# A change to a kernel

A Trainium2 kernel in raw Bass. Each change is traced through the code before it is run; then its result is given, and at the end why.

## The inputs

From the reference program:

~~~python
kernel_name = 'mk_adj_preln_d1_adj_r2_b8da49'
_drawn_inputs = setup_inputs
def setup_inputs(seed: int=0):
    np.random.seed(seed)
    _w = jnp.asarray
    def _rec_inputs():
        import jax
        import jax.numpy as jnp
        _gk = jax.random.key(seed)
        x = 7.22e-05 + 1 * jax.random.normal(jax.random.fold_in(_gk, 1), (32, 256, 1024), jnp.float32)
        _w = (1.0 + jnp.arange(256, dtype=jnp.float32)) ** (-0.5)
        _w = _w / _w.mean()
        _pij = jnp.clip(0.0078125 * _w[:, None] * _w[None, :], 0.0, 1.0)
        _a = jax.random.uniform(jax.random.fold_in(_gk, 2), (256, 256)) < _pij
        _a = jnp.logical_or(_a, jnp.swapaxes(_a, -1, -2))
        _a = jnp.logical_or(_a, jnp.eye(256, dtype=bool))
        _af = _a.astype(jnp.float32)
        _af = _af * jax.random.uniform(jax.random.fold_in(_gk, 3), (256, 256), jnp.float32, 0.05, 0.0885215)
        adj = _af
        return (x, adj)
    x, adj = _rec_inputs()
    def _L0_gnn_setup():
        import jax, jax.numpy as jnp
        import numpy as np
        B, S, N = (8, 256, 1024)
        HID = 256
        K = 8
        def _construct_adj(x, k):
            Bn, Sn, Nn = x.shape
            fv = x.mean(axis=1)
            nf = fv / jnp.linalg.norm(fv, axis=1, keepdims=True)
            sim = nf[:, :, None] * nf[:, None, :]
            kk = min(k, Nn - 1)
            _, idx = jax.lax.top_k(sim, kk + 1)
            idx = idx[..., 1:]
            b_ix = jnp.arange(Bn)[:, None, None]
            r_ix = jnp.arange(Nn)[None, :, None]
            adj = jnp.zeros((Bn, Nn, Nn), x.dtype).at[b_ix, r_ix, idx].set(1.0)
            adj = jnp.maximum(adj, jnp.swapaxes(adj, 1, 2))
            d = jnp.arange(Nn)
            adj = adj.at[:, d, d].set(1.0)
            return adj
        def _gc(x, adj, W, b):
            deg = adj.sum(axis=2, keepdims=True)
            deg = jnp.where(deg == 0, jnp.ones_like(deg), deg)
            h = x @ W.T + b
            return jnp.einsum('bij,bjh->bih', adj / deg, h)
        key = jax.random.key(seed)
        k0, k1, k2 = jax.random.split(key, 3)
        x = jax.random.normal(k0, (B, S, N), jnp.float32)
        W1 = jax.random.normal(k1, (HID, S), jnp.float32) * 0.02
        b1 = jnp.zeros((HID,), jnp.float32)
        W2 = jax.random.normal(k2, (S, HID), jnp.float32) * 0.02
        b2 = jnp.zeros((S,), jnp.float32)
        return {'x': x, 'W1': W1, 'b1': b1, 'W2': W2, 'b2': b2}
    _L0_gnn_all = _L0_gnn_setup()
    _L0_gnn_in = {k: v for k, v in _L0_gnn_all.items() if k in ('b1', 'b2')}
    del _L0_gnn_all
    return {'x': x, 'adj': adj, 'L0_gnn_b1': _L0_gnn_in['b1'], 'L0_gnn_b2': _L0_gnn_in['b2']}
def setup_inputs(seed=0):
    import zlib
    import numpy as np
    out = dict(_drawn_inputs(seed))
    spreads = {'L0_gnn_b1': (0.0, 0.555), 'L0_gnn_b2': (0.0, 0.1)}
    factors = {}
    for name, (base, spread) in spreads.items():
        noise = np.random.default_rng([zlib.crc32(name.encode()), seed]).standard_normal(out[name].shape)
        drawn = base * np.exp(spread * noise) if base else spread * noise
        out[name] = jnp.asarray(drawn.astype(out[name].dtype))
    for name, factor in factors.items():
        out[name] = (out[name] * factor).astype(out[name].dtype)
    return out
~~~

## The kernel

This version passes the check below. Parts that the changes do not touch are left out, as marked.

~~~python
import concourse.bass as bass
from concourse import mybir
from concourse.alu_op_type import AluOpType as ALU
from contextlib import ExitStack
ACT = mybir.ActivationFunctionType
AX = mybir.AxisListType
F32 = mybir.dt.float32
F16 = mybir.dt.float16
BF16 = mybir.dt.bfloat16
U32 = mybir.dt.uint32
B, S, N = 32, 256, 1024
P = 128
KC = S // P
HALF = 512
NH = N // HALF
TOPK = 8
NC = 8
NU = TOPK
U0 = 1
DEG = float(TOPK + 1)
EPS = 1e-5
BIG = 2.0 ** 100
PAD = 8
TK = 9
LANES = 32
PARTS = 3
GB = P // LANES
SIZES = (4,) * 8
NG = len(SIZES)
FIRST = [sum(SIZES[:g]) for g in range(NG)]
GROUP = [g for g in range(NG) for _ in range(SIZES[g])]
LANE = [n - FIRST[GROUP[n]] for n in range(B)]
NX, NHL, NHF = 12, 10, 3
RB = 8
RG = 3
HMAX = 32.0
TINY = 2.0 ** -40
ROOM = 2.0 ** 14
CLASS_WANT = (1, -2, 0, -3)
UMARK = 16.0
def node_class_constants():
# ... lines 42 to 65 left out
    base[:, 32:64] = np.tile(const, GB)
# ... lines 67 to 69 left out
C_BASE = C_PICK + 64
C_ISU = C_BASE + 96
C_MINE = C_ISU + GB
C_ALL = C_MINE + GB
def gnn_kernel(nc, x, adj_t, bias1, bias1_row, bias2_row, consts, out):
    x_v = x.rearrange("b (k p) n -> b p k n", p=P)
    out_v = out.rearrange("b (k p) n -> b p k n", p=P)
    with ExitStack() as ctx:
        def sb(name, shape, dt=F32):
            return ctx.enter_context(nc.sbuf_tensor(name, shape, dt))
        def sem(name):
            return ctx.enter_context(nc.semaphore(name))
# ... lines 82 to 144 left out
        ps = [ctx.enter_context(nc.psum_tensor(f"ps{i}", [P, KC, HALF], F32)) for i in range(3)]
        pf = ctx.enter_context(nc.psum_tensor("pf", [P, HALF], F32))
        pm = ctx.enter_context(nc.psum_tensor("pm", [P, HALF], F32))
# ... lines 148 to 151 left out
        def scal(i):
            return sc[:, i:i + 1]
# ... lines 154 to 179 left out
        n_ready = sem("n_ready")
        nd_ready = sem("nd_ready")
        rdeg_ready = sem("rdeg_ready")
        gathered = sem("gathered")
# ... lines 184 to 188 left out
        wq1_ready = sem("wq1_ready")
        v1_ready = sem("v1_ready")
        row_ps = sem("row_ps")
        row_x = sem("row_x")
        row_a = sem("row_a")
        row_t = sem("row_t")
# ... lines 195 to 205 left out
        l1_ps = sem("l1_ps")
        hi2_ready = sem("hi2_ready")
        lo2_ready = sem("lo2_ready")
        l2_ps = sem("l2_ps")
        done = sem("done")
        def batches(g):
            return range(FIRST[g], FIRST[g] + SIZES[g])
        def is_group(g):
            return 0 <= g < NG
        def is_batch(n):
            return 0 <= n < B
        def ends(g):
            if g < 0:
                return 0
            return FIRST[g] + SIZES[g] if g < NG else B
        def front(g, q):
            if g + 1 >= NG:
                return None
            n = max(ends(g + 1) - 1, 0) + q
            stop = max(ends(g + 2) - 1, 0) if g + 2 < NG else B
            return n if n < stop else None
        def unit(g, i):
            of = NH * SIZES[g]
            layer, u = (1, i) if i < of else (2, i - of)
            return layer, FIRST[g] + u // NH, u % NH
        def units(g, q):
            return [unit(g, i) for i in range(q * SIZES[g], (q + 1) * SIZES[g])] if is_group(g) else []
        def place(layer, n, half):
            g = GROUP[n]
            return 2 * NH * FIRST[g] + (layer - 1) * NH * SIZES[g] + NH * LANE[n] + half
        def unit_of_place(i):
            g = max(k for k in range(NG) if 2 * NH * FIRST[k] <= i)
            return unit(g, i - 2 * NH * FIRST[g])
        def hold(dve, s, value, column):
            dve.wait_ge(s, value)
            dve.memset(spare[:, column:column + 1], 0.0)
        block = ctx.enter_context(nc.Block())
        @block.sync
        def _(sp):
            def load(n):
                for k in range(KC):
                    sp.dma_start(xs[:, n % NX, k], x_v[n, :, k]).then_inc(x_in[n % NX][k], 16)
            load(0)
            for dst, src in ((wt[:], adj_t.rearrange("(k p) o -> p k o", p=P)), (cs[:], consts),
                             (b1[:], bias1), (b1r[:], bias1_row.to_broadcast([P, S])),
                             (b2r[:], bias2_row.to_broadcast([P, S]))):
                sp.dma_start(dst, src).then_inc(loaded, 16)
            for n in range(1, NX):
                load(n)
            for n in range(B):
                sp.wait_ge(done, NH * (n + 1))
                sp.dma_start(out_v[n], xs[:, n % NX]).then_inc(stored[n % NX], 16)
                if n >= 1 and n - 1 + NX < B:
                    sp.wait_ge(stored[(n - 1) % NX], 16 * ((n - 1) // NX + 1))
                    load(n - 1 + NX)
            for n in range(B - NX, B):
                sp.wait_ge(stored[n % NX], 16 * (n // NX + 1))
        @block.tensor
        def _(pe):
            pe.wait_ge(const_ready, 5)
            pe.wait_ge(wabs, 1)
            for k in range(KC):
                last = pe.matmul(pm_r, ones[:], wa[:, k], start=(k == 0), stop=(k == KC - 1))
            last.then_inc(wsum, 1)
            def main(layer, n, half):
                slot, cols = n % NHL, slice(half * HALF, (half + 1) * HALF)
                i = place(layer, n, half)
                if i >= 3:
                    was, m, h = unit_of_place(i - 3)
                    pe.wait_ge(lo2_ready if was == 1 else done, NH * m + h + 1)
                if layer == 1:
                    pe.wait_ge(lo_ready, KC * (n + 1))
                else:
                    pe.wait_ge(lo2_ready, NH * n + half + 1)
                    if half == 0:
                        pe.wait_ge(yu_put, n + 1)
                if i == 0:
                    pe.wait_ge(w_ready, 1)
                for m in range(KC):
                    o = slice(m * P, (m + 1) * P)
                    for k in range(KC):
                        for w, part in ((wh, 0), (wh, 1), (wl, 0)):
                            pe.matmul(ps[i % 3][:, m], w[:, k, o], hl[:, slot, part, k, cols],
                                      start=(k == 0 and w is wh and part == 0), stop=False)
            def rows(layer, n, half):
                g, cols = GROUP[n], slice(half * HALF, (half + 1) * HALF)
                i = place(layer, n, half)
                if half == 0:
                    pe.wait_ge(l1w_ready if layer == 1 else l2w_ready, GB * g + LANE[n] + 1)
                if half == 0 and n == FIRST[g]:
                    pe.wait_ge(onehot_ready, g + 1)
                w = (l1w if layer == 1 else l2w)[:, LANE[n]]
                for m in range(KC):
                    last = pe.matmul(ps[i % 3][:, m], w[:, m * P:(m + 1) * P], onehot[:, g % 2, cols],
                                     start=False, stop=True)
                last.then_inc(l1_ps if layer == 1 else l2_ps, 1)
            def means(g, half):
                cols = slice(half * HALF, (half + 1) * HALF)
                pe.wait_ge(lo_ready, KC * ends(g))
                if NH * g + half > 0:
                    pe.wait_ge(fv_copied, NH * g + half)
                for k in range(KC):
                    for part in range(2):
                        for n in batches(g):
                            o = slice(LANE[n] * LANES, (LANE[n] + 1) * LANES)
                            last = pe.matmul(pf[o, :], ones_h[:, 0:LANES], hl[:, n % NHL, part, k, cols],
                                             start=(k == 0 and part == 0), stop=(k == KC - 1 and part == 1))
                last.then_inc(fv_ready, 1)
            def class_sizes(g):
                pe.wait_ge(cr_ready, 2 * (g + 1))
                if g > 0:
                    pe.wait_ge(row_x, 2 * g)
                    pe.wait_ge(v1_ready, KC * g)
                pe.matmul(pm_n, ones_h[:], cr[:], start=True, stop=True).then_inc(n_ready, 1)
            def plain_rows(g):
                pe.wait_ge(q1r_ready, g + 1)
                pe.wait_ge(nd_ready, g + 1)
                for k in range(KC):
                    last = pe.matmul(pm_r, q1r[:, k].rearrange("p b c -> p (b c)"), wt[:, k],
                                     start=(k == 0), stop=(k == KC - 1))
                last.then_inc(row_ps, 1)
            def times_q1(g):
                pe.wait_ge(q1_ready, 4 * (g + 1))
                pe.wait_ge(row_x, 2 * g + 1)
                for m in range(KC):
                    for k in range(KC):
                        last = pe.matmul(pm_q[:, m], wt[:, k, m * P:(m + 1) * P], q1[:, k],
                                         start=(k == 0), stop=(k == KC - 1))
                last.then_inc(wq1_ready, 1)
            def times_q2(g):
                pe.wait_ge(q2_ready, KC * (g + 1))
                pe.wait_ge(v1_ready, KC * (g + 1))
                for k in range(KC):
                    last = pe.matmul(pm_r, q2[:, k].rearrange("p b c -> p (b c)"), wt[:, k],
                                     start=(k == 0), stop=(k == KC - 1))
                last.then_inc(row_ps, 1)
            for g in range(-2, NG):
                for i, u in enumerate(units(g, 0)):
                    main(*u)
                    rows(*u)
                    if i == 0:
                        times_q1(g)
                if is_group(g + 1):
                    means(g + 1, 0)
                if not is_group(g) and is_group(g + 1):
                    means(g + 1, 1)
                for i, u in enumerate(units(g, 1)):
                    main(*u)
                    rows(*u)
                    if i == 1 and is_group(g + 1):
                        means(g + 1, 1)
                third = units(g, 2)
                for u in third[:2]:
                    main(*u)
                if is_group(g):
                    times_q2(g)
                for u in third[2:3]:
                    main(*u)
                for u in third[:3]:
                    rows(*u)
                for u in third[3:]:
                    main(*u)
                    rows(*u)
                fourth = units(g, 3)
                for u in fourth[:1]:
                    main(*u)
                    rows(*u)
                if is_group(g + 1):
                    class_sizes(g + 1)
                for u in fourth[1:2]:
                    main(*u)
                    rows(*u)
                for u in fourth[2:3]:
                    main(*u)
                    rows(*u)
                if is_group(g + 1):
                    plain_rows(g + 1)
                for u in fourth[3:]:
                    main(*u)
                    rows(*u)
        @block.scalar
        def _(act):
            act.wait_ge(const_ready, 5)
            act.activation(spare[:, 6:7], eps[:], ACT.Sqrt)
            act.wait_ge(loaded, 16 * 5)
            act.activation(wa, wt[:], ACT.Abs).then_inc(wabs, 1)
            def prepare():
                act.wait_ge(scale_ready, 1)
                act.activation(wh[:], wt[:], ACT.Copy, scale=scal(S_)).then_inc(w_hi, 1)
            def root(n):
                if not is_batch(n):
                    return
                act.wait_ge(mv_done, KC * (n + 1))
                act.activation(std[:, n % RB], mv[:, n % RB, :, 1], ACT.Sqrt, bias=eps[:]
                               ).then_inc(std_ready, 1)
            def h_chunk(n, k):
                c = KC * n + k
                if k == 0:
                    act.wait_ge(coef_ready, n + 1)
                if c == NHF - 1:
                    act.wait_ge(wsum, 1)
                if c >= NHF:
                    act.wait_ge(lo_ready, c - NHF + 1)
                act.activation(hf[:, c % NHF], xs[:, n % NX, k], ACT.Relu, bias=nbias[:, n % RB, k:k + 1],
                               scale=rstd[:, n % RB, k:k + 1],
                               accum_out=s_all[:, GROUP[n] % RG, LANE[n], k:k + 1]).then_inc(h_ready, 1)
            def h_hi(n, k):
                c = KC * n + k
                act.wait_ge(h_ready, c + 1)
                if n >= NHL:
                    act.wait_ge(l2_ps, NH * (n - NHL + 1))
                act.activation(hl[:, n % NHL, 0, k], hf[:, c % NHF], ACT.Copy).then_inc(hi_ready, 1)
            def means_copy(g, half):
                act.wait_ge(fv_ready, NH * g + half + 1)
                if half == 0 and g > 0:
                    act.wait_ge(topk, TK * g)
                act.activation(fv[:, half * HALF:(half + 1) * HALF], pf[:], ACT.Copy).then_inc(fv_copied, 1)
            def y_hi(n, half):
                i, g = place(1, n, half), GROUP[n]
                act.wait_ge(l1_ps, NH * n + half + 1)
                for m in range(KC):
                    last = act.activation(hl[:, n % NHL, 0, m, half * HALF:(half + 1) * HALF], ps[i % 3][:, m],
                                          ACT.Relu, accum_out=acc[:, g % 2, half, m, LANE[n]:LANE[n] + 1])
                last.then_inc(hi2_ready, 1)
            def class_values(g):
                act.wait_ge(wq1_ready, g + 1)
                if g > 1:
                    act.wait_ge(q2_ready, KC * (g - 1))
                for m in range(KC):
                    act.activation(v1[:, g % 2, m], pm_q[:, m], ACT.Relu, bias=b1[:, m:m + 1]
                                   ).then_inc(v1_ready, 1)
            def split_rows(r):
                act.wait_ge(row_x, r + 1)
                act.activation(ra[:], rx[:], ACT.Copy).then_inc(row_a, 1)
                act.wait_ge(row_t, r + 1)
                act.activation(rb[:], rt[:], ACT.Copy).then_inc(row_b, 1)
            def make_h(n, k):
                if n is not None:
                    h_chunk(n, k)
                    h_hi(n, k)
            for g in range(-2, NG):
                for q in range(4):
                    n = front(g, q)
                    us = units(g, q) if q < 2 else []
                    if q == 0 and g == -2:
                        root(0)
                    if q == 1 and is_group(g + 1):
                        means_copy(g + 1, 0)
                    make_h(n, 0)
                    for u in us[0:1]:
                        y_hi(*u[1:])
                    if q == 0 and is_group(g):
                        class_values(g)
                    make_h(n, 1)
                    if q == 2 and is_group(g):
                        split_rows(2 * g + 1)
                    for u in us[1:2]:
                        y_hi(*u[1:])
                    if n is not None:
                        root(n + 1)
                    if q == 1 and is_group(g + 1):
                        means_copy(g + 1, 1)
                    for u in us[2:]:
                        y_hi(*u[1:])
                    if g == -2 and q == 1:
                        prepare()
                    if q == 3 and is_group(g + 1):
                        split_rows(2 * (g + 1))
        @block.gpsimd
        def _(pool):
            pool.memset(eps[:], EPS).then_inc(const_ready, 1)
            pool.memset(ones[:], 1.0).then_inc(const_ready, 1)
            pool.memset(q1r[:], 0.0).then_inc(const_ready, 1)
            pool.memset(q2[:], 0.0).then_inc(const_ready, 1)
            pool.memset(ones_h[:], 1.0).then_inc(const_ready, 1)
            NEWTON = 6
            def coefs(n):
                if not is_batch(n):
                    return
                base, s = NEWTON * n, n % RB
                var, mean, r = mv[:, s, :, 1], mv[:, s, :, 0], r0[:, s]
                pool.wait_ge(r0_ready, n + 1)
                pool.tensor_tensor(nw[:, 0], r, r, ALU.mult).then_inc(newton, 1)
                pool.tensor_scalar(nw[:, 1], var, EPS, 1.0, ALU.add, ALU.mult).then_inc(newton, 1)
                pool.tensor_scalar(nw[:, 4], mean, -1.0, 0.0, ALU.mult, ALU.add).then_inc(newton, 1)
                pool.wait_ge(newton, base + 2)
                pool.tensor_tensor(nw[:, 2], nw[:, 0], nw[:, 1], ALU.mult).then_inc(newton, 1)
                pool.wait_ge(newton, base + 4)
                pool.tensor_scalar(nw[:, 3], nw[:, 2], -0.5, 1.5, ALU.mult, ALU.add).then_inc(newton, 1)
                pool.wait_ge(newton, base + 5)
                pool.tensor_tensor(rstd[:, s], nw[:, 3], r, ALU.mult).then_inc(newton, 1)
                pool.wait_ge(newton, base + 6)
                pool.tensor_tensor(nbias[:, s], nw[:, 4], rstd[:, s], ALU.mult).then_inc(coef_ready, 1)
            def gather(n):
                g, j, slot = GROUP[n], LANE[n], n % NHL
                if n == FIRST[g]:
                    pool.wait_ge(idx_ready, g + 1)
                    if g > 0:
                        pool.wait_ge(sums_ready, 2 * g)
                        pool.wait_ge(q1_ready, 4 * g)
                with ExitStack() as regs:
                    at = [regs.enter_context(pool.register(f"at{n}_{t}")) for t in range(TOPK)]
                    pool.reg_load(at, idx[j * LANES:j * LANES + 1, 0:TOPK])
                    for t in range(TOPK):
                        v = pool.snap(at[t], min_val=0, max_val=N - 1)
                        pool.tensor_copy(gat[:, j, t], hl[:, slot, :, :, bass.ds(v, 1)].rearrange(
                            "p a k o -> p a (k o)")).then_inc(gathered, 1)
                pool.tensor_tensor(hu[:, j], hl[:, slot, 0, :, U0:U0 + NU], hl[:, slot, 1, :, U0:U0 + NU],
                                   ALU.add).then_inc(hu_ready, 1)
            def plain_q1(g):
                pool.wait_ge(sums_ready, 2 * g + 1)
                if g > 0:
                    pool.wait_ge(row_ps, 2 * g - 1)
                src = s_t[:].rearrange("p b k -> p k b").unsqueeze(3).to_broadcast([P, KC, GB, PARTS])
                dst = q1r[:, :, :, 0:PARTS * NC].rearrange("p k b (j c) -> p k b j c", c=NC)[:, :, :, :, 0]
                pool.tensor_scalar(dst, src, scal(S_), 1.0, ALU.mult, ALU.mult).then_inc(q1r_ready, 1)
            def class_q1(g):
                s = g % 2
                pool.wait_ge(sums_ready, 2 * (g + 1))
                pool.wait_ge(rdeg_ready, g + 1)
                if g > 0:
                    pool.wait_ge(wq1_ready, g)
                kb = "p b k -> p k b"
                q = q1[:, :, 0:32].rearrange("p k (b c) -> p k b c", b=GB)
                for src, cols in ((s_t[:], slice(0, NC, 4)), (s_u[:], slice(2, NC, 4)),
                                  (s_all[:, g % RG], slice(1, NC, 2))):
                    n = NC // cols.step
                    pool.tensor_tensor(q[:, :, :, cols],
                                       src.rearrange(kb).unsqueeze(3).to_broadcast([P, KC, GB, n]),
                                       rdeg[:, s, :, cols].unsqueeze(1).to_broadcast([P, KC, GB, n]),
                                       ALU.mult).then_inc(q1_ready, 1)
                full = [P, KC, GB, NU]
                pool.tensor_tensor(q1u[:], hu[:].rearrange("p b k u -> p k b u"),
                                   s_t[:].rearrange(kb).unsqueeze(3).to_broadcast(full), ALU.add
                                   ).then_inc(q1_step, 1)
                pool.tensor_scalar(rdeg9[:, s], rdeg[:, s], DEG, 1.0, ALU.mult, ALU.mult).then_inc(q1_step, 1)
                pool.tensor_scalar(kr[:], rdeg[:, s], DEG, scal(S_99), ALU.mult, ALU.mult).then_inc(q1_step, 1)
                pool.wait_ge(q1_step, 3 * (g + 1))
                pool.tensor_tensor(q1[:, :, 32:64].rearrange("p k (b u) -> p k b u", b=GB), q1u[:],
                                   rdeg[:, s, :, 4:5].unsqueeze(1).to_broadcast(full), ALU.mult
                                   ).then_inc(q1_ready, 1)
            STEPS = 12
            def class_sums(g):
                s = g % 2
                step = [STEPS * g]
                def add(o, a, b, op=ALU.add):
                    pool.tensor_tensor(o, a, b, op).then_inc(class_step, 1)
                    step[0] += 1
                    pool.wait_ge(class_step, step[0])
                n = nd[:, s, 0:32].rearrange("p (b c) -> p b c", b=GB)
                v = [v1[:, s, m, 0:32].rearrange("p (b c) -> p b c", b=GB) for m in range(KC)]
                vk = v1[:, s, :, 0:32].rearrange("p m (b c) -> p m b c", b=GB)
                o = p2
                pool.wait_ge(v1_ready, KC * (g + 1))
                for m in range(KC):
                    add(nv[:, m], n, v[m], op=ALU.mult)
                add(pt[:, 0], nv[:, :, :, 1], nv[:, :, :, 3])
                add(pt[:, 2], nv[:, :, :, 5], nv[:, :, :, 7])
                add(o[:, :, :, 0], pt[:, 0], pt[:, 2])
                add(o[:, :, :, 1], pt[:, 0], pt[:, 2])
                add(pt[:, 1], nv[:, :, :, 2], nv[:, :, :, 6])
                for c in (4, 5, 7):
                    add(o[:, :, :, c], o[:, :, :, 0], pt[:, 1])
                add(pt[:, 3], pt[:, 2], nv[:, :, :, 6])
                add(o[:, :, :, 2], pt[:, 3], vk[:, :, :, 2])
                pool.tensor_tensor(pt[:, 4], nv[:, :, :, 3], pt[:, 1], ALU.add).then_inc(p2_ready, 1)
                pool.tensor_tensor(pt[:, 5], nv[:, :, :, 1], vk[:, :, :, 3], ALU.add).then_inc(p2_ready, 1)
                pool.wait_ge(p2_ready, 4 * g + 2)
                pool.tensor_tensor(o[:, :, :, 6], pt[:, 4], pt[:, 2], ALU.add).then_inc(p2_ready, 1)
                pool.tensor_tensor(o[:, :, :, 3], pt[:, 5], pt[:, 3], ALU.add).then_inc(p2_ready, 1)
            USTEPS = 7
            def u_nodes(g):
                s, base = g % 2, USTEPS * g
                full = [P, KC, GB, NU]
                mask = nd[:, s, 64:96].rearrange("p (b u) -> p b u", b=GB)
                for m in range(KC):
                    pool.tensor_tensor(yu[:, m], v1[:, s, m, 32:64].rearrange("p (b u) -> p b u", b=GB), mask,
                                       ALU.mult).then_inc(u_step, 1)
# ... lines 584 to 600 left out
            def put_u(n):
                g = GROUP[n]
                if n == FIRST[g]:
                    pool.wait_ge(yhl_ready, 2 * (g + 1))
                pool.wait_ge(lo2_ready, NH * n + 1)
                pool.tensor_copy(hl[:, n % NHL, :, :, U0:U0 + NU], yhl[:, LANE[n]]).then_inc(yu_put, 1)
            LATE = 5
# ... lines 608 to 632 left out
            for g in range(-2, NG):
                for q in range(4):
                    n = front(g, q)
                    if g == -2 and q == 0:
                        coefs(0)
                    if q == 0 and is_group(g):
                        class_sums(g)
                        u_nodes(g)
                    if q < 2:
                        for layer, b, half in units(g, q):
                            if half == 0:
                                put_u(b)
                    if q == 2 and is_group(g):
                        late_sums(g)
                    if q == 2 and is_group(g + 1):
                        for b in batches(g + 1):
                            gather(b)
                    if q == 3 and is_group(g + 1):
                        plain_q1(g + 1)
                    if n is not None:
                        coefs(n + 1)
                    if q == 3 and is_group(g + 1):
                        class_q1(g + 1)
        @block.vector
        def _(dve):
            def stats(n, k, halves=(0, 1)):
                if n is None or not is_batch(n):
                    return
                dve.wait_ge(x_in[n % NX][k], 16 * (n // NX + 1))
                for half in halves:
                    dve.bn_stats(bn[:, n % 2, k, half], xs[:, n % NX, k, half * HALF:(half + 1) * HALF]
                                 ).then_inc(stats_done, 1)
            def mean_var(n):
                if n is None or not is_batch(n):
                    return
                hold(dve, stats_done, NH * KC * (n + 1), 0)
                for k in range(KC):
                    dve.bn_aggr(mv[:, n % RB, k], bn[:, n % 2, k].rearrange("p a c -> p (a c)")
                                ).then_inc(mv_done, 1)
            def root_inverse(n):
                if n is None or not is_batch(n):
                    return
                dve.wait_ge(std_ready, n + 1)
                dve.reciprocal(r0[:, n % RB], std[:, n % RB]).then_inc(r0_ready, 1)
            def h_lo(n, k):
                if n is None:
                    return
                c = KC * n + k
                dve.wait_ge(hi_ready, c + 1)
                dve.tensor_tensor(hl[:, n % NHL, 1, k], hf[:, c % NHF], hl[:, n % NHL, 0, k], ALU.subtract
                                  ).then_inc(lo_ready, 1)
            def y_lo(n, half):
                cols = slice(half * HALF, (half + 1) * HALF)
                dve.wait_ge(hi2_ready, NH * n + half + 1)
                dve.scalar_tensor_tensor(hl[:, n % NHL, 1, :, cols], ps[place(1, n, half) % 3][:], 0.0,
                                         hl[:, n % NHL, 0, :, cols], ALU.max, ALU.subtract
                                         ).then_inc(lo2_ready, 1)
            def final(n, half):
                cols = slice(half * HALF, (half + 1) * HALF)
                dve.wait_ge(l2_ps, NH * n + half + 1)
                dve.scalar_tensor_tensor(xs[:, n % NX, :, cols], ps[place(2, n, half) % 3][:], scal(S_C2),
                                         xs[:, n % NX, :, cols], ALU.mult, ALU.add).then_inc(done, 1)
            def top_a(g):
                base = TK * g
                dve.wait_ge(fv_copied, NH * (g + 1))
                dve.memset(fv[:, N:N + PAD], -1.0).then_inc(topk, 1)
                hold(dve, topk, base + 1, 1)
                dve.max(top[:, 0], fv[:]).then_inc(topk, 1)
                dve.tensor_scalar(kind[:], fv[:, 0:N], 0.0, None, ALU.is_gt).then_inc(topk, 1)
                dve.wait_ge(topk, base + 3)
                dve.memset(top[:, 0, 1:8], -1.0).then_inc(topk, 1)
            def top_b(g):
                hold(dve, topk, TK * g + 4, 2)
                dve.match_replace(fv[:], top[:, 0], fv[:], -1e-30).then_inc(topk, 1)
            def top_c(g):
                hold(dve, topk, TK * g + 5, 3)
                dve.max(top[:, 1], fv[:]).then_inc(topk, 1)
            def top_d(g):
                hold(dve, topk, TK * g + 6, 4)
                dve.max_index(idx[:], top[:, 1], fv[:]).then_inc(idx_ready, 1)
            def top_e(g):
                hold(dve, idx_ready, g + 1, 5)
                dve.match_replace(fv[:], top[:, 1], fv[:], -3.0).then_inc(topk, 1)
            def kinds(g):
                base = TK * g
                dve.wait_ge(topk, base + 7)
                dve.scalar_tensor_tensor(kind[:], fv[:, 0:N], 0.0, kind[:], ALU.min, ALU.add).then_inc(topk, 1)
                dve.wait_ge(topk, base + 8)
                dve.tensor_scalar(kind[:, U0:U0 + NU], kind[:, U0:U0 + NU], UMARK, None, ALU.add
                                  ).then_inc(topk, 1)
            def classes(g):
                dve.wait_ge(topk, TK * (g + 1))
                dve.tensor_scalar(onehot[:, g % 2], kind[:], cs[:, C_WANT:C_WANT + 1], None, ALU.is_equal,
                                  ALU.add, accum_out=count[:]).then_inc(onehot_ready, 1)
            def class_counts(g):
                dve.wait_ge(onehot_ready, g + 1)
                dve.tensor_scalar(cr[:, 0:64], cs[:, C_PICK:C_PICK + 64], count[:], None, ALU.mult
                                  ).then_inc(cr_ready, 1)
                full = [P, GB, NU]
                dve.tensor_tensor(cr[:, 64:96].rearrange("p (b u) -> p b u", b=GB),
                                  onehot[:, g % 2, U0:U0 + NU].unsqueeze(1).to_broadcast(full),
                                  cs[:, C_ISU:C_ISU + GB].unsqueeze(2).to_broadcast(full), ALU.mult
                                  ).then_inc(cr_ready, 1)
            def class_degrees(g):
                dve.wait_ge(n_ready, g + 1)
                dve.tensor_tensor(nd[:, g % 2], pm_n, cs[:, C_BASE:C_BASE + 96], ALU.add).then_inc(nd_ready, 1)
            def inverse_degrees(g):
                dve.wait_ge(nd_ready, g + 1)
                dve.reciprocal(rdeg[:, g % 2].rearrange("p b c -> p (b c)"), nd[:, g % 2, 32:64]
                               ).then_inc(rdeg_ready, 1)
            def top_sums(g):
                dve.wait_ge(gathered, TOPK * ends(g))
                dve.tensor_reduce(s_t[:], gat[:].rearrange("p b u a k -> p b k (u a)"), AX.X, ALU.add
                                  ).then_inc(sums_ready, 1)
            def u_sums(g):
                dve.wait_ge(hu_ready, ends(g))
                dve.tensor_reduce(s_u[:], hu[:], AX.X, ALU.add).then_inc(sums_ready, 1)
            def rows_x(r):
                dve.wait_ge(row_ps, r + 1)
                dve.tensor_tensor(rx[:], pm_r, (b1r if r % 2 == 0 else b2r)[:], ALU.add).then_inc(row_x, 1)
            def rows_t(r):
                dve.wait_ge(row_a, r + 1)
                dve.scalar_tensor_tensor(rt[:], ra[:], cs[:, C_NEG1:C_NEG1 + 1], rx[:], ALU.mult, ALU.add
                                         ).then_inc(row_t, 1)
            def rows_w(r):
                dve.wait_ge(row_b, r + 1)
                out_w, ready = (l1w, l1w_ready) if r % 2 == 0 else (l2w, l2w_ready)
                dve.scalar_tensor_tensor(lw[:, r % 2], rb[:], cs[:, C_NEG2:C_NEG2 + 1], rt[:],
                                         ALU.mult, ALU.add).then_inc(row_w, 1)
                dve.wait_ge(row_w, r + 1)
                for b in range(GB):
                    dve.tensor_scalar(out_w[:, b], lw[:, r % 2], cs[:, C_MINE + b:C_MINE + b + 1], None, ALU.mult
                                      ).then_inc(ready, 1)
            def make_scale():
                step = [0]
                def then(instruction):
                    instruction.then_inc(scale_step, 1)
                    step[0] += 1
                def settle():
                    dve.wait_ge(scale_step, step[0])
                dve.wait_ge(loaded, 16 * 5)
                then(dve.tensor_reduce(bound[:, 0:1], b1r[:], AX.X, ALU.max))
                then(dve.tensor_reduce(bound[:, 1:2], b1r[:], AX.X, ALU.min))
                then(dve.memset(expo[:, 0:1], 0x7F800000))
                dve.wait_ge(wsum, 1)
                then(dve.tensor_reduce(bound[:, 2:3], pm_r, AX.X, ALU.max))
                settle()
                then(dve.scalar_tensor_tensor(bound[:, 3:4], bound[:, 1:2], -1.0, bound[:, 0:1], ALU.mult, ALU.max))
                settle()
                then(dve.scalar_tensor_tensor(bound[:, 4:5], bound[:, 2:3], HMAX, bound[:, 3:4], ALU.mult, ALU.add))
                settle()
                then(dve.tensor_scalar(bound[:, 3:4], bound[:, 4:5], DEG, TINY, ALU.mult, ALU.max))
                settle()
                then(dve.tensor_tensor(expo[:, 1:2], bound[:, 3:4].bitcast(U32), expo[:, 0:1], ALU.bitwise_and))
                settle()
                then(dve.tensor_tensor(expo[:, 2:3], expo[:, 1:2], expo[:, 0:1], ALU.bitwise_xor))
                settle()
                power, inverse = expo[:, 1:2].bitcast(F32), expo[:, 2:3].bitcast(F32)
                then(dve.tensor_scalar(scal(S_), inverse, ROOM / 2, None, ALU.mult))
                then(dve.tensor_scalar(scal(S_I), power, 1 / ROOM, None, ALU.mult))
                settle()
                then(dve.tensor_scalar(scal(S_9), scal(S_), DEG, None, ALU.mult))
                then(dve.tensor_scalar(scal(S_9I), scal(S_I), 1 / DEG, None, ALU.mult))
                then(dve.scalar_tensor_tensor(scal(S_99), scal(S_), DEG, scal(S_), ALU.mult, ALU.mult))
                then(dve.scalar_tensor_tensor(scal(S_C2), scal(S_I), 1 / DEG ** 2, scal(S_I), ALU.mult, ALU.mult))
                settle()
                then(dve.tensor_scalar(scal(S_81), scal(S_99), DEG, None, ALU.mult))
                then(dve.tensor_scalar(plain9[:], cs[:, C_PLAIN:C_PLAIN + 1], scal(S_9), None, ALU.mult))
                dve.wait_ge(scale_step, step[0])
                dve.tensor_scalar(b1r[:], b1r[:], plain9[:], cs[:, C_SHUT:C_SHUT + 1], ALU.mult, ALU.add
                                  ).then_inc(scale_ready, 1)
                dve.tensor_scalar(b2r[:], b2r[:], scal(S_81), None, ALU.mult).then_inc(scale_ready, 1)
            def weights_lo():
                dve.wait_ge(w_hi, 1)
                dve.scalar_tensor_tensor(wl[:], wt[:], scal(S_), wh[:], ALU.mult, ALU.subtract).then_inc(w_ready, 1)
            stats(0, 0)
            stats(0, 1)
            mean_var(0)
            root_inverse(0)
            for g in range(-2, NG):
                here, to = is_group(g), is_group(g + 1)
                n, us = front(g, 0), units(g, 0)
                after = None if n is None else n + 1
                for u in units(g - 1, 3)[3:]:
                    final(*u[1:])
                stats(after, 0)
                h_lo(n, 0)
                for u in us[:1]:
                    y_lo(*u[1:])
                stats(after, 1)
                mean_var(after)
                h_lo(n, 1)
                for u in us[1:2]:
                    y_lo(*u[1:])
                root_inverse(after)
                for u in us[2:]:
                    y_lo(*u[1:])
                n, us = front(g, 1), units(g, 1)
                after = None if n is None else n + 1
                if g == -2:
                    make_scale()
                stats(after, 0)
                h_lo(n, 0)
                for u in us[:1]:
                    y_lo(*u[1:])
                stats(after, 1)
                mean_var(after)
                h_lo(n, 1)
                for u in us[1:2]:
                    y_lo(*u[1:])
                root_inverse(after)
                if to:
                    top_a(g + 1)
                for u in us[2:3]:
                    y_lo(*u[1:])
                if to:
                    top_b(g + 1)
                    top_c(g + 1)
                for u in us[3:]:
                    y_lo(*u[1:])
                if to:
                    top_d(g + 1)
                n, us = front(g, 2), units(g, 2)
                after = None if n is None else n + 1
                stats(after, 0)
                if here:
                    rows_x(2 * g + 1)
                stats(after, 1, (0,))
                if here:
                    rows_t(2 * g + 1)
                stats(after, 1, (1,))
                if here:
                    rows_w(2 * g + 1)
                mean_var(after)
                for u in us[:1]:
                    final(*u[1:])
                h_lo(n, 0)
                root_inverse(after)
                for u in us[1:2]:
                    final(*u[1:])
                h_lo(n, 1)
                if g == -2:
                    weights_lo()
                for u in us[2:3]:
                    final(*u[1:])
                if to:
                    top_e(g + 1)
                    kinds(g + 1)
                for u in us[3:]:
                    final(*u[1:])
                n, us = front(g, 3), units(g, 3)
                after = None if n is None else n + 1
                if to:
                    top_sums(g + 1)
                    u_sums(g + 1)
                    classes(g + 1)
                    class_counts(g + 1)
                h_lo(n, 0)
                for u in us[:1]:
                    final(*u[1:])
                if to:
                    class_degrees(g + 1)
                    inverse_degrees(g + 1)
                stats(after, 0)
                stats(after, 1)
                mean_var(after)
                h_lo(n, 1)
                for u in us[1:2]:
                    final(*u[1:])
                root_inverse(after)
                if to:
                    rows_x(2 * (g + 1))
                for u in us[2:3]:
                    final(*u[1:])
                if to:
                    rows_t(2 * (g + 1))
                    rows_w(2 * (g + 1))
            for u in units(NG - 1, 3)[3:]:
                final(*u[1:])
_OUT = (B, S, N)
def kernel(x, adj, L0_gnn_b1, L0_gnn_b2):
    import numpy as np
    import concourse.bacc as bacc
    from concourse.bass_utils import run_bass_kernel_spmd
    nc = bacc.Bacc("TRN2", target_bir_lowering=False, num_devices=1, dynamic_dma_scratch_size=1024)
    arrays = {
        "x_dram": np.ascontiguousarray(x),
        "adj_t_dram": np.ascontiguousarray(np.asarray(adj).T),
        "b1_dram": np.ascontiguousarray(np.asarray(L0_gnn_b1).reshape(KC, P).T),
        "b1_row_dram": np.ascontiguousarray(np.asarray(L0_gnn_b1).reshape(1, S)),
        "b2_row_dram": np.ascontiguousarray(np.asarray(L0_gnn_b2).reshape(1, S)),
        "consts_dram": node_class_constants(),
    }
    args = [nc.dram_tensor(name, a.shape, mybir.dt.from_np(a.dtype), kind="ExternalInput").ap()
            for name, a in arrays.items()]
    out = nc.dram_tensor("out_dram", _OUT, F32, kind="ExternalOutput").ap()
    gnn_kernel(nc, *args, out)
    r = run_bass_kernel_spmd(nc, [arrays], core_ids=[0])
    return r.results[0]["out_dram"]
~~~

## The check

Each version is built for the chip and then run in the instruction-level simulator with its race detector on. The run must end, and the outputs must be finite and agree with the reference within bounds. A version can fail by a data race, a semaphore race, a deadlock, NaN or inf, wrong values, a read of memory that it has not written, or a refusal by the build. The simulator fills memory that was never written with NaN and refuses most reads of bytes that still belong to an earlier tile.

## Change 1, to the kernel above

~~~diff
--- before.py
+++ after.py
@@ -313,20 +313,19 @@
                 last.then_inc(fv_ready, 1)
             def class_sizes(g):
                 pe.wait_ge(cr_ready, 2 * (g + 1))
-                if g > 0:
-                    pe.wait_ge(row_x, 2 * g)
-                    pe.wait_ge(v1_ready, KC * g)
+                pe.wait_ge(row_x, 2 * g + 1)
                 pe.matmul(pm_n, ones_h[:], cr[:], start=True, stop=True).then_inc(n_ready, 1)
             def plain_rows(g):
                 pe.wait_ge(q1r_ready, g + 1)
-                pe.wait_ge(nd_ready, g + 1)
+                if g > 0:
+                    pe.wait_ge(row_x, 2 * g)
                 for k in range(KC):
                     last = pe.matmul(pm_r, q1r[:, k].rearrange("p b c -> p (b c)"), wt[:, k],
                                      start=(k == 0), stop=(k == KC - 1))
                 last.then_inc(row_ps, 1)
             def times_q1(g):
                 pe.wait_ge(q1_ready, 4 * (g + 1))
-                pe.wait_ge(row_x, 2 * g + 1)
+                pe.wait_ge(nd_ready, g + 1)
                 for m in range(KC):
                     for k in range(KC):
                         last = pe.matmul(pm_q[:, m], wt[:, k, m * P:(m + 1) * P], q1[:, k],
@@ -371,15 +370,12 @@
                     main(*u)
                     rows(*u)
                 if is_group(g + 1):
-                    class_sizes(g + 1)
-                for u in fourth[1:2]:
-                    main(*u)
-                    rows(*u)
-                for u in fourth[2:3]:
+                    plain_rows(g + 1)
+                for u in fourth[1:3]:
                     main(*u)
                     rows(*u)
                 if is_group(g + 1):
-                    plain_rows(g + 1)
+                    class_sizes(g + 1)
                 for u in fourth[3:]:
                     main(*u)
                     rows(*u)
@@ -873,6 +869,9 @@
                 h_lo(n, 1)
                 if g == -2:
                     weights_lo()
+                if to and here:
+                    top_sums(g + 1)
+                    u_sums(g + 1)
                 for u in us[2:3]:
                     final(*u[1:])
                 if to:
@@ -883,30 +882,32 @@
                 n, us = front(g, 3), units(g, 3)
                 after = None if n is None else n + 1
                 if to:
+                    classes(g + 1)
+                    class_counts(g + 1)
+                if to and not here:
                     top_sums(g + 1)
                     u_sums(g + 1)
-                    classes(g + 1)
-                    class_counts(g + 1)
-                h_lo(n, 0)
+                stats(after, 0)
                 for u in us[:1]:
                     final(*u[1:])
                 if to:
-                    class_degrees(g + 1)
-                    inverse_degrees(g + 1)
-                stats(after, 0)
+                    rows_x(2 * (g + 1))
+                h_lo(n, 0)
+                if to:
+                    rows_t(2 * (g + 1))
                 stats(after, 1)
+                if to:
+                    rows_w(2 * (g + 1))
                 mean_var(after)
-                h_lo(n, 1)
                 for u in us[1:2]:
                     final(*u[1:])
                 root_inverse(after)
+                h_lo(n, 1)
                 if to:
-                    rows_x(2 * (g + 1))
+                    class_degrees(g + 1)
+                    inverse_degrees(g + 1)
                 for u in us[2:3]:
                     final(*u[1:])
-                if to:
-                    rows_t(2 * (g + 1))
-                    rows_w(2 * (g + 1))
             for u in units(NG - 1, 3)[3:]:
                 final(*u[1:])
 _OUT = (B, S, N)
~~~

### Trace

1. Hunks in order.
 - PE `class_sizes`: drops `row_x >= 2g` and `v1_ready >= KC*g`, gains `row_x >= 2g+1`. Touches `pm_n`.
 - PE `plain_rows`: drops `nd_ready`, gains `row_x >= 2g` for g > 0. Touches `pm_r`.
 - PE `times_q1`: `row_x >= 2g+1` becomes `nd_ready >= g+1`. Touches `pm_q`.
 - PE fourth quarter: `plain_rows(g + 1)` now precedes units 1 and 2, and `class_sizes(g + 1)` follows them.
 - DVE third quarter: `top_sums`/`u_sums` move up before the third `final` when `to and here`.
 - DVE fourth quarter: `classes`, `class_counts`, then sums only at g = -1, `stats(after, 0)`, `final`, `rows_x`, `h_lo(n, 0)`, `rows_t`, `stats(after, 1)`, `rows_w`, `mean_var(after)`, `final`, `root_inverse`, `h_lo(n, 1)`, `class_degrees`, `inverse_degrees`, `final`.

2. Does the PE order leave a reader of the shared `pm` tensor uncovered? `pm` is [P, 512] F32, one 2 KiB bank. The view definitions are left out, so any PE write is treated as touching any view's bank. The chain is now `plain_rows(G)`, `class_sizes(G)`, `times_q1(G)`, `times_q2(G)`.
 - `plain_rows(G)` follows `times_q2(G-1)`, whose reader is `rows_x(2G-1)`. That raises `row_x` to 2G, which is waited for. The earlier ACT readers of `pm_q` were covered by `v1_ready >= KC*G` inside `times_q2(G-1)`.
 - `class_sizes(G)` waits for `row_x` 2G+1, the read by `rows_x(2G)`.
 - `times_q1(G)` waits for `nd_ready` G+1, the read by `class_degrees(G)`.
 - `times_q2(G)` waits for `v1_ready`.
 Each PE write therefore follows the last foreign read. For G = 0, `plain_rows(0)` needs `q1r_ready` 1, hence `sums_ready` 1, which DVE issues after `make_scale` has settled its read of `pm_r`. The ordering closes.

3. Do the early sums stall or overwrite? At g = 0, `top_sums(1)` waits `gathered >= 64` and `u_sums(1)` waits `hu_ready >= 8`. The Pool gathers of group 1 need `idx_ready` 2, given by `top_d(1)` in DVE's second quarter, plus `sums_ready` 2 and `q1_ready` 4. None of these comes from a later DVE line. The overwrite of `s_t` follows `q1_ready` 4 through the gather wait. `late_sums` is partly left out and precedes the gathers on Pool; its body stays open. No fault is shown here.

4. Is `cr` or `count` overwritten early? `class_degrees(G-1)` waited `n_ready >= G`, so the PE read of `cr` is finished before `class_counts(G)` on the same DVE queue. Closed.

5. Can `rows_t` in the fourth quarter be reached and passed? First trip: g = -1, q = 3. `front(-1, 3)` is n = max(ends(0)-1, 0)+3 = 6, and stop is 7, so n = 6 and after = 7.
 - DVE: `rows_x(0)` needs `row_ps` 1, from `plain_rows(0)`. That needs `q1r_ready` 1, from Pool's `plain_q1(0)`, which needs `sums_ready` 1, issued just before. `rows_x(0)` passes.
 - `h_lo(6, 0)` needs `hi_ready` 13, from ACT's `make_h(6, 0)`. `coef_ready` 7 comes from Pool's `coefs(6)` in the preceding quarter. It passes.
 - `rows_t(0)` executes `dve.wait_ge(row_a, r + 1)`, so `row_a >= 1`.

6. Who gives `row_a` 1? Only ACT's `split_rows(0)`, under `if q == 3 and is_group(g + 1)`, the last item of that quarter. Before it, ACT executes `make_h(6, 1)` and then `if n is not None: root(n + 1)`, so `root(7)`. Batch 7 exists, and `root(7)` executes `act.wait_ge(mv_done, KC * (n + 1))`, which is `mv_done >= 16`.

7. Who raises `mv_done` from 14 to 16? `mean_var(7)` alone. The preceding quarter has n = 5, after = 6, which ends at 14. The next iteration's first quarter has n = 7, after = 8. `mean_var(7)` is therefore only this quarter's `mean_var(after)`, now placed after `rows_t(0)`, `stats(7, 1)` and `rows_w(0)` on the same DVE stream.

8. Could another line break the cycle? DVE's wait for `row_a` holds back its later instructions. ACT likewise stands at `mv_done >= 16` in program order, with `split_rows(0)` behind it; the Trainium skill describes ScalarE and VectorE queues as strict FIFO. The diff has no ACT hunk. DVE needs `row_a`, ACT needs `mv_done`, and each value sits behind the other's wait. Before the change, `mean_var(after)` stood ahead of `rows_t(2 * (g + 1))`.

9. Does the third quarter have the same shape? `rows_t(2g+1)` also precedes `mean_var` there, but ACT runs `split_rows(2 * g + 1)` at q = 2 before `root(n + 1)`. That place is sound, so the fault belongs to the fourth quarter alone.

10. Weighing: the `pm` reordering and the earlier sums hold on the printed lines. The ACT/DVE cycle at g = -1, q = 3 does not depend on timing, and it comes before any layer work could yield an output. The forecast is a deadlock, with DVE at `row_a >= 1` and ACT at `mv_done >= 16`.

Verdict before the run: it deadlocks (chance of passing: 2 in 100).

### Result

The version deadlocked.

~~~text
DeadlockException: Deadlock detected!
simulate(): machine quiescent with 27 timeline(s) still parked — deadlock:
  core 0 I-279: parked on SemWait { wait: SyncWait { sync_type: semaphore, id: 177, ant_name: Some("l1w_ready"), wait_mode: sem_ge_imm, wait_value: Some(1), wait_reg: None }, receive_overhead_ns: 12 }
  core 0 I-2891: parked on SemWait { wait: SyncWait { sync_type: semaphore, id: 146, ant_name: Some("mv_done"), wait_mode: sem_ge_imm, wait_value: Some(16), wait_reg: None }, receive_overhead_ns: 8 }
  core 0 I-3905: parked on SemWait { wait: SyncWait { sync_type: semaphore, id: 148, ant_name: Some("r0_ready"), wait_mode: sem_ge_imm, wait_value: Some(8), wait_reg: None }, receive_overhead_ns: 35 }
[cut]
~~~

## Trying a fix

Steps 5 to 7 found this. I-2891's `mv_done` 16 is ACT's `root(7)`; I-3905's `r0_ready` 8 is Pool's `coefs(7)`; I-279's `l1w_ready` 1 awaits `rows_w(0)`. DVE's `row_a` entry is absent from the cut message. ACT must split rows before `root`, as step 9's third quarter does.

~~~diff
--- before.py
+++ after.py
@@ -456,4 +456,6 @@
                     if q == 2 and is_group(g):
                         split_rows(2 * g + 1)
+                    if q == 3 and is_group(g + 1):
+                        split_rows(2 * (g + 1))
                     for u in us[1:2]:
                         y_hi(*u[1:])
@@ -466,6 +468,4 @@
                     if g == -2 and q == 1:
                         prepare()
-                    if q == 3 and is_group(g + 1):
-                        split_rows(2 * (g + 1))
         @block.gpsimd
         def _(pool):
~~~

ACT now gives `row_a` and `row_b` before it waits for `mv_done`, so DVE passes `rows_t` and `rows_w` and reaches `mean_var`. The two row waits of ACT need only DVE lines ahead of `mean_var`; `make_h(n, 1)` needs only earlier `h_lo` results. At g = 6 no batch is in front and the rows still split. The left-out body of `late_sums` remains a small risk beside the earlier sums. Chance of passing: 90 in 100.

The patched version passed the check.

The passing run confirms that the ACT/DVE cycle is gone and that, with the moved edits together, no second fault shows; it was not run on a chip. The patch cures the fault and keeps the whole change. It gives up only the place of `root(n + 1)` ahead of the row split on ACT. The try's "At g = 6 no batch is in front" is false at q = 0, where `front(6, 0)` = 31; it holds at q = 3, the quarter of the moved split. The try's "only" for `make_h(n, 1)` leaves out its waits for `h_ready`, which ACT itself gives, and from batch 10 on for `l2_ps`, a count that `make_h(n, 0)` has already waited for.

## Why change 1 failed

The deciding rule is in-order issue on ACT and on DVE: a wait holds back every later instruction of its stream, so two streams that each wait ahead of what the other needs cannot move. The code gives the waits, and the Trainium skill's TensorE page calls the ScalarE and VectorE queues strict FIFO. The try's "must" is too strict: `stats(after, 1)` and `mean_var(after)` ahead of `rows_t`, the order before the change, would also let ACT pass `root`. A chip would hang too (not run).

The trace in hindsight. Steps 5 to 8 decided it and hold. Step 3 left `late_sums` open, whose definition is left out whole and not partly as that step says, and step 2 treated the omitted `pm` views as one bank. The deadlock settles neither, but the patched version kept those PE and DVE edits and passed in the simulator.

To carry over. When an engine's work is reordered around a handshake with another engine, write both engines' sequences for one quarter side by side. For each wait, find the increment that gives its count: the stream that holds that increment must be able to reach it without any increment that stands behind the wait.
